# Reworked start-up of the first batch: constant fills of the query and key stacks, the first q/k projection, and the order of weight splits on the scalar, vector and pool engines

A Trainium2 kernel in raw Bass, reviewed for correctness before it was run.

## The reference

~~~python
import numpy as np
import jax
import jax.numpy as jnp
def _softmax(x, axis=-1):
    return jax.nn.softmax(x, axis=axis)
def _gelu(x):
    return jax.nn.gelu(x, approximate=True)
def _silu(x):
    return jax.nn.silu(x)
def _sigmoid(x):
    return jax.nn.sigmoid(x)
def _layernorm(x, axis=-1, eps=1e-05):
    m = jnp.mean(x, axis=axis, keepdims=True)
    v = jnp.var(x, axis=axis, keepdims=True)
    return (x - m) / jnp.sqrt(v + eps)
def _scatter_add(tgt, idx, src, axis=0):
    return tgt.at[idx].add(src)
def _segment_sum(src, seg, n):
    return jax.ops.segment_sum(src, seg, n)
kernel_name = 'mk_recurrent_d2_jaxref_r4_1934f0'
def setup_inputs(seed: int=0):
    np.random.seed(seed)
    _w = jnp.asarray
    def _L0_attn_setup():
        import jax, jax.numpy as jnp
        import numpy as np
        B, T, D_IN, D_OUT, NH = (4, 512, 256, 256, 16)
        HD = D_OUT // NH
        SCALE = 1.0 / float(np.sqrt(HD))
        key = jax.random.key(seed)
        k1, k2, k3 = jax.random.split(key, 3)
        x = jax.random.normal(k1, (B, T, D_IN), dtype=jnp.float32)
        w_qkv = jax.random.normal(k2, (3 * D_OUT, D_IN), dtype=jnp.float32) / np.sqrt(D_IN)
        w_out = jax.random.normal(k3, (D_OUT, D_OUT), dtype=jnp.float32) / np.sqrt(D_OUT)
        return {'x': x, 'w_qkv': w_qkv, 'w_out': w_out}
    _L0_attn_in = _L0_attn_setup()
    def _L0_ffn_setup():
        import jax, jax.numpy as jnp
        import numpy as np
        DIM = 256
        HIDDEN = 768
        SCALE = 1.0 / 127.0
        def _dequant(w_int, dtype):
            return w_int.astype(dtype) * jnp.asarray(SCALE, dtype)
        key = jax.random.key(seed)
        k_x, k_g, k_u, k_d = jax.random.split(key, 4)
        x = jax.random.normal(k_x, (4, 512, DIM), dtype=jnp.float32)
        w_gate = jax.random.randint(k_g, (HIDDEN, DIM), -127, 128, dtype=jnp.int32)
        w_up = jax.random.randint(k_u, (HIDDEN, DIM), -127, 128, dtype=jnp.int32)
        w_down = jax.random.randint(k_d, (DIM, HIDDEN), -127, 128, dtype=jnp.int32)
        return {'x': x, 'w_gate': w_gate, 'w_up': w_up, 'w_down': w_down}
    _L0_ffn_in = _L0_ffn_setup()
    def _L1_attn_setup():
        import jax, jax.numpy as jnp
        import numpy as np
        from jax import lax
        D_MODEL = 256
        SEQ_LEN = 2048
        ORDER = 2
        BATCH = 2
        def _hyena_fwd(x, in_proj_w, in_proj_b, short_w, short_b, fw1, fb1, fw2, fb2, fw3, fb3, out_w, out_b):
            B, L, C = x.shape
            proj = (x @ in_proj_w + in_proj_b).reshape(B, L, C, ORDER + 1)
            v = proj[..., 0]
            x_branches = [proj[..., i] for i in range(1, ORDER + 1)]
            vc = v.transpose(0, 2, 1)
            vc = lax.conv_general_dilated(vc, short_w, window_strides=(1,), padding=((1, 1),), feature_group_count=C, dimension_numbers=('NCH', 'OIH', 'NCH'))
            v = (vc + short_b[None, :, None]).transpose(0, 2, 1)
            pos = jnp.linspace(0.0, 1.0, L, dtype=x.dtype)[:, None]
            h = jax.nn.gelu(pos @ fw1 + fb1, approximate=False)
            h = jax.nn.gelu(h @ fw2 + fb2, approximate=False)
            coefs = (h @ fw3 + fb3).reshape(L, C, ORDER)
            n = 2 * L
            v_fft = jnp.fft.rfft(v, n=n, axis=1)
            output = v
            for i in range(ORDER):
                h_fft = jnp.fft.rfft(coefs[:, :, i], n=n, axis=0)
                conv = jnp.fft.irfft(v_fft * h_fft[None], n=n, axis=1)[:, :L, :]
                output = x_branches[i] * conv
            return output @ out_w + out_b
        key = jax.random.key(seed)
        ks = jax.random.split(key, 16)
        s = 0.02
        return {'x': jax.random.normal(ks[0], (BATCH, SEQ_LEN, D_MODEL), jnp.float32), 'in_proj_w': jax.random.normal(ks[1], (D_MODEL, D_MODEL * (ORDER + 1)), jnp.float32) * s, 'in_proj_b': jax.random.normal(ks[2], (D_MODEL * (ORDER + 1),), jnp.float32) * s, 'short_w': jax.random.normal(ks[3], (D_MODEL, 1, 3), jnp.float32) * 0.5, 'short_b': jax.random.normal(ks[4], (D_MODEL,), jnp.float32) * s, 'fw1': jax.random.normal(ks[5], (1, 64), jnp.float32) * 0.5, 'fb1': jax.random.normal(ks[6], (64,), jnp.float32) * s, 'fw2': jax.random.normal(ks[7], (64, 128), jnp.float32) * 0.1, 'fb2': jax.random.normal(ks[8], (128,), jnp.float32) * s, 'fw3': jax.random.normal(ks[9], (128, D_MODEL * ORDER), jnp.float32) * 0.05, 'fb3': jax.random.normal(ks[10], (D_MODEL * ORDER,), jnp.float32) * s, 'out_w': jax.random.normal(ks[11], (D_MODEL, D_MODEL), jnp.float32) * s, 'out_b': jax.random.normal(ks[12], (D_MODEL,), jnp.float32) * s}
    _L1_attn_in = _L1_attn_setup()
    def _L1_ffn_setup():
        import jax, jax.numpy as jnp
        import numpy as np
        B, S, D, DO = (4, 512, 256, 256)
        E, K = (20, 2)
        key = jax.random.key(seed)
        ks = jax.random.split(key, 6)
        sc_d = 1.0 / np.sqrt(D)
        sc_h = 1.0 / np.sqrt(D // 4)
        return {'x': jax.random.normal(ks[0], (B, S, D), jnp.float32), 'wg1': jax.random.normal(ks[1], (D, D // 4), jnp.float32) * sc_d, 'bg1': jnp.zeros((D // 4,), jnp.float32), 'wg2': jax.random.normal(ks[2], (D // 4, 2 * E), jnp.float32) * sc_h, 'bg2': jnp.zeros((2 * E,), jnp.float32), 'We': jax.random.normal(ks[3], (E, D, DO), jnp.float32) * sc_d, 'be': jnp.zeros((E, DO), jnp.float32)}
    _L1_ffn_in = _L1_ffn_setup()
    _d = {'L0_attn_x': _L0_attn_in['x'], 'L0_attn_w_qkv': _L0_attn_in['w_qkv'], 'L0_attn_w_out': _L0_attn_in['w_out'], 'L0_ffn_w_gate': _L0_ffn_in['w_gate'], 'L0_ffn_w_up': _L0_ffn_in['w_up'], 'L0_ffn_w_down': _L0_ffn_in['w_down'], 'L1_attn_in_proj_w': _L1_attn_in['in_proj_w'], 'L1_attn_in_proj_b': _L1_attn_in['in_proj_b'], 'L1_attn_short_w': _L1_attn_in['short_w'], 'L1_attn_short_b': _L1_attn_in['short_b'], 'L1_attn_fw1': _L1_attn_in['fw1'], 'L1_attn_fb1': _L1_attn_in['fb1'], 'L1_attn_fw2': _L1_attn_in['fw2'], 'L1_attn_fb2': _L1_attn_in['fb2'], 'L1_attn_fw3': _L1_attn_in['fw3'], 'L1_attn_fb3': _L1_attn_in['fb3'], 'L1_attn_out_w': _L1_attn_in['out_w'], 'L1_attn_out_b': _L1_attn_in['out_b'], 'L1_ffn_wg1': _L1_ffn_in['wg1'], 'L1_ffn_bg1': _L1_ffn_in['bg1'], 'L1_ffn_wg2': _L1_ffn_in['wg2'], 'L1_ffn_bg2': _L1_ffn_in['bg2'], 'L1_ffn_We': _L1_ffn_in['We'], 'L1_ffn_be': _L1_ffn_in['be']}
    _x0 = _d['L0_attn_x']
    _d['L0_attn_x'] = jax.random.normal(jax.random.fold_in(jax.random.key(seed), 1), (8, 512, 256), dtype=_x0.dtype)
    del _x0
    return _d
def reference(L0_attn_x, L0_attn_w_qkv, L0_attn_w_out, L0_ffn_w_gate, L0_ffn_w_up, L0_ffn_w_down, L1_attn_in_proj_w, L1_attn_in_proj_b, L1_attn_short_w, L1_attn_short_b, L1_attn_fw1, L1_attn_fb1, L1_attn_fw2, L1_attn_fb2, L1_attn_fw3, L1_attn_fb3, L1_attn_out_w, L1_attn_out_b, L1_ffn_wg1, L1_ffn_bg1, L1_ffn_wg2, L1_ffn_bg2, L1_ffn_We, L1_ffn_be):
    def _L0_attn_ref(x, w_qkv, w_out):
        import jax, jax.numpy as jnp
        import numpy as np
        B, T, D_IN, D_OUT, NH = (4, 512, 256, 256, 16)
        HD = D_OUT // NH
        SCALE = 1.0 / float(np.sqrt(HD))
        b, t, _ = x.shape
        qkv = jnp.einsum('btd,ed->bte', x, w_qkv)
        qkv = qkv.reshape(b, t, 3, NH, HD)
        q, k, v = jnp.moveaxis(qkv, 2, 0)
        scores = jnp.einsum('bqhd,bkhd->bhqk', q, k) * SCALE
        causal_bias = (1.0 - jnp.tril(jnp.ones((t, t), dtype=x.dtype))) * -10000.0
        scores = scores + causal_bias
        attn = jax.nn.softmax(scores, axis=-1)
        out = jnp.einsum('bhqk,bkhd->bqhd', attn, v)
        out = out.reshape(b, t, D_OUT)
        return jnp.einsum('btd,ed->bte', out, w_out)
    def _L0_ffn_ref(x, w_gate, w_up, w_down):
        import jax, jax.numpy as jnp
        import numpy as np
        DIM = 256
        HIDDEN = 768
        SCALE = 1.0 / 127.0
        def _dequant(w_int, dtype):
            return w_int.astype(dtype) * jnp.asarray(SCALE, dtype)
        wg = _dequant(w_gate, x.dtype)
        wu = _dequant(w_up, x.dtype)
        wd = _dequant(w_down, x.dtype)
        gate = jnp.einsum('bsd,hd->bsh', x, wg)
        up = jnp.einsum('bsd,hd->bsh', x, wu)
        h = jax.nn.silu(gate) * up
        return jnp.einsum('bsh,dh->bsd', h, wd)
    def _L1_attn_ref(x, in_proj_w, in_proj_b, short_w, short_b, fw1, fb1, fw2, fb2, fw3, fb3, out_w, out_b):
        import jax, jax.numpy as jnp
        import numpy as np
        from jax import lax
        D_MODEL = 256
        SEQ_LEN = 2048
        ORDER = 2
        BATCH = 2
        def _hyena_fwd(x, in_proj_w, in_proj_b, short_w, short_b, fw1, fb1, fw2, fb2, fw3, fb3, out_w, out_b):
            B, L, C = x.shape
            proj = (x @ in_proj_w + in_proj_b).reshape(B, L, C, ORDER + 1)
            v = proj[..., 0]
            x_branches = [proj[..., i] for i in range(1, ORDER + 1)]
            vc = v.transpose(0, 2, 1)
            vc = lax.conv_general_dilated(vc, short_w, window_strides=(1,), padding=((1, 1),), feature_group_count=C, dimension_numbers=('NCH', 'OIH', 'NCH'))
            v = (vc + short_b[None, :, None]).transpose(0, 2, 1)
            pos = jnp.linspace(0.0, 1.0, L, dtype=x.dtype)[:, None]
            h = jax.nn.gelu(pos @ fw1 + fb1, approximate=False)
            h = jax.nn.gelu(h @ fw2 + fb2, approximate=False)
            coefs = (h @ fw3 + fb3).reshape(L, C, ORDER)
            n = 2 * L
            v_fft = jnp.fft.rfft(v, n=n, axis=1)
            output = v
            for i in range(ORDER):
                h_fft = jnp.fft.rfft(coefs[:, :, i], n=n, axis=0)
                conv = jnp.fft.irfft(v_fft * h_fft[None], n=n, axis=1)[:, :L, :]
                output = x_branches[i] * conv
            return output @ out_w + out_b
        return _hyena_fwd(x, in_proj_w, in_proj_b, short_w, short_b, fw1, fb1, fw2, fb2, fw3, fb3, out_w, out_b)
    def _L1_ffn_ref(x, wg1, bg1, wg2, bg2, We, be):
        import jax, jax.numpy as jnp
        import numpy as np
        B, S, D, DO = (4, 512, 256, 256)
        E, K = (20, 2)
        Bv, Sv, Dv = x.shape
        xf = x.reshape(-1, Dv)
        h = jax.nn.gelu(xf @ wg1 + bg1, approximate=False)
        logits = (xf @ 0.0 + (h @ wg2 + bg2))[:, :E] if False else (h @ wg2 + bg2)[:, :E]
        probs = jax.nn.softmax(logits, axis=-1)
        top_vals, top_idx = jax.lax.top_k(probs, K)
        N = xf.shape[0]
        gates = jnp.zeros((N, E), xf.dtype).at[jnp.arange(N)[:, None], top_idx].set(top_vals)
        def body(y, eb):
            We_e, be_e, g_e = eb
            return (y + g_e[:, None] * (xf @ We_e + be_e), None)
        y0 = jnp.zeros((N, be.shape[-1]), xf.dtype)
        y, _ = jax.lax.scan(body, y0, (We, be, gates.T))
        return y.reshape(Bv, Sv, -1)
    x = L0_attn_x
    xn = _layernorm(x, axis=-1)
    s = _L0_attn_ref(xn, L0_attn_w_qkv, L0_attn_w_out)
    g = _silu(_L0_ffn_ref(xn, L0_ffn_w_gate, L0_ffn_w_up, L0_ffn_w_down))
    x = x + s * g
    xn = _layernorm(x, axis=-1)
    s = _L1_attn_ref(xn, L1_attn_in_proj_w, L1_attn_in_proj_b, L1_attn_short_w, L1_attn_short_b, L1_attn_fw1, L1_attn_fb1, L1_attn_fw2, L1_attn_fb2, L1_attn_fw3, L1_attn_fb3, L1_attn_out_w, L1_attn_out_b)
    g = _silu(_L1_ffn_ref(xn, L1_ffn_wg1, L1_ffn_bg1, L1_ffn_wg2, L1_ffn_bg2, L1_ffn_We, L1_ffn_be))
    x = x + s * g
    return x
_drawn_inputs = setup_inputs
def setup_inputs(seed=0):
    import zlib
    import numpy as np
    out = dict(_drawn_inputs(seed))
    spreads = {'L1_ffn_bg1': (0.0, 0.1), 'L1_ffn_bg2': (0.0, 0.1), 'L1_ffn_be': (0.0, 0.1)}
    factors = {}
    for name, (base, spread) in spreads.items():
        noise = np.random.default_rng([zlib.crc32(name.encode()), seed]).standard_normal(out[name].shape)
        drawn = base * np.exp(spread * noise) if base else spread * noise
        out[name] = jnp.asarray(drawn.astype(out[name].dtype))
    for name, factor in factors.items():
        out[name] = (out[name] * factor).astype(out[name].dtype)
    return out
~~~

## The kernel before

This version passed the check below.

Parts that the change does not touch are left out, as marked.

~~~python
import math
import numpy as np
import concourse.bass as bass
from concourse import mybir
from contextlib import ExitStack
F32 = mybir.dt.float32
F32R = mybir.dt.float32r
F16 = mybir.dt.float16
I32 = mybir.dt.int32
U32 = mybir.dt.uint32
ALU = mybir.AluOpType
ACT = mybir.ActivationFunctionType
AX = mybir.AxisListType
P = 128
B, T, C = 8, 512, 256
NT = T // P
CC = C // P
NH, HD = 16, 16
NG, GH = 4, 4
SCALE = 1.0 / math.sqrt(HD)
FF = 768
NF = FF // P
QSCALE = 1.0 / 127.0
EPS = 1e-5
MASK = -10000.0 / SCALE
KS = 96
HG = 64
NE, TOPK = 20, 2
NBLK = B * T * TOPK // P + NE
CAP = B * T
NROWS = NE * CAP
FQ = 512
NQ = FQ // P
HI, LO = 0, 1
EARLY = 3
FIRST_HALF = 3
ZW = 448
M0 = 64
PAIRS = ((HI, HI), (HI, LO), (LO, HI))
Q_PARTS, K_PARTS = zip(*PAIRS)
def at_least(eng, sem, value):
    if isinstance(value, int) and value <= 0:
        return
    eng.wait_ge(sem, value)
def program(nc, x, wqkvT, woutT, wguT, wdT, wg1, bg1, wg2, bg2, winT, bin_, short, wo2, bo2, fw1, fb1, fw2, fb2,
            fw3, fb3, We, be, ident_c, ramp_c, pos_c, dft_c, idft_c, out):
    x1_rows = nc.dram_tensor("x1_rows", (B, T, C), F32, kind="Internal").ap()
    xn2T_parts = nc.dram_tensor("xn2T_parts", (B, P, 2, CC, T), F32, kind="Internal").ap()
    qk_parts = nc.dram_tensor("qk_parts", (2, 2, P, 2, T), F32, kind="Internal").ap()
    slots_in = nc.dram_tensor("slots_in", (NROWS, C), F32, kind="Internal").ap()
    slots_out = nc.dram_tensor("slots_out", (NBLK * P, C), F32, kind="Internal").ap()
    ctx = ExitStack()
    with ctx:
        sem = lambda name: ctx.enter_context(nc.semaphore(name))
# ... lines 55 to 111 left out
        V = keep("V", [P, NT, NH, 2 * HD])
        G = keep("G", [P, NT, C])
# ... lines 114 to 164 left out
        HN = at("HN", [P, 2, 2, C], Wqkv_at)
# ... lines 166 to 178 left out
        HA = at("HA", [P, 2, 2, C], Wgu_at + size(Fwd.shape, F32))
        HB = at("HB", [P, 2, 2, C], Wd_at)
# ... lines 181 to 203 left out
        Z = at("Z", [P, 2, NQ, C], st_at)
# ... lines 205 to 207 left out
        AHEAD, RING, HALF = 12, 6, 3
# ... lines 209 to 231 left out
        EACH = 4
        e_in = [sem(f"e_in{n}") for n in range(NE // EACH)]
        E_IN = 16 * (CC + 1)
        PS = ctx.enter_context(nc.psum_tensor("PS", [P, 8, T], F32))
# ... lines 236 to 245 left out
        U = {n: sem("u_" + n) for n in """xT_in win_in inv_in wo_in edges vx_ps vx_sb conv0 conv tr v2_hi v2_lo vf_ps vf_sb
# ... lines 247 to 250 left out
        PLAN_STEPS = 25
        SPECTRUM_BANK = {(0, 0): 0, (0, 1): 4, (1, 0): 6, (1, 1): 7}
# ... lines 253 to 266 left out
        ND = 20
# ... lines 268 to 277 left out
        X_BANK = (4, 5, 0, 1)
# ... lines 279 to 320 left out
        def project_out(pe, b, last):
            pe.wait_ge(U["o_sb"], 2 * (b + 1))
            pe.wait_ge(U["v2_lo"], B if last else b + 2)
            if last:
                pe.wait_ge(U["s_sb"], 2 * b)
# ... lines 326 to 331 left out
        def projected(act, b, tiles):
            for m in tiles:
# ... lines 334 to 336 left out
                dst = vt[:, m, 1:T + 1] if m < 2 else x2_of(b, m - 2)
                act.activation(dst, PS[:, X_BANK[m] if b == 0 else m, :], ACT.Identity, bias=binc[:, m:m + 1]).then_inc(U["vx_sb"], 1)
        def first_tap(act, b):
            for m in range(CC):
                act.wait_ge(U["vx_sb"], 4 * b + m + 1)
                if m == 0:
                    at_least(act, U["tr"], b)
                    act.wait_ge(U["edges"], 2 if b > 0 else 1)
                act.activation(cv[:, 0, m, :], vt[:, m, 0:T], ACT.Identity, scale=shortc[:, m, 0:1],
                               bias=shortc[:, m, 3:4]).then_inc(U["conv0"], 1)
# ... lines 347 to 351 left out
        def transformed(act, b):
            for n in range(4):
# ... lines 354 to 356 left out
                act.activation(Vf[:, n // 2, 2 * (n % 2):2 * (n % 2) + 2, :].rearrange("p q c -> p (q c)"),
                               PS[:, n, :], ACT.Copy).then_inc(U["vf_sb"], 1)
        def short_filter(dve, b):
            for k in (1, 2):
                for m in range(CC):
# ... lines 362 to 366 left out
                    if k == 2:
                        dve.wait_ge(U["vx_sb"], 4 * b + 2)
                        dve.wait_ge(U["edges"], 2 if b > 0 else 1)
                    dve.scalar_tensor_tensor(out=cv[:, 2 - k, m, :], in0=vt[:, m, k:k + T],
                                             scalar=shortc[:, m, k:k + 1],
# ... lines 372 to 431 left out
        FILTER_PARTS = 7
        EARLY_PIECES = 8
# ... lines 434 to 439 left out
        def spectrum_of_both(dve):
            dve.wait_ge(h_fix, 2)
            flat = lambda ap: ap.rearrange("p q c -> p (q c)")
            for part in (HA, HB, HN):
                dve.scalar_tensor_tensor(out=flat(part[:, 1, :, :]), in0=flat(part[:, 0, :, :]),
                                         scalar=st_f[:, 0, T // 2:T // 2 + 1], in1=flat(part[:, 1, :, :]),
                                         op0=ALU.mult, op1=ALU.add).then_inc(h_fix, 1)
        def gated(dve, b):
            for m in range(CC):
                dve.wait_ge(U["y_ps"], 2 * b + m + 1)
# ... lines 450 to 452 left out
        def branch_out(dve, b, halves=range(2)):
            for n in halves:
# ... lines 455 to 457 left out
                dve.tensor_tensor(s2[:, bass.ds(NT * b + 2 * n, 2), :],
                                  PS[:, 4 + n, :].rearrange("p (t c) -> p t c", t=2),
                                  bo2b[:, :].unsqueeze(1).to_broadcast([P, 2, C]), ALU.add
                                  ).then_inc(U["s_sb"], 1)
        def next_rows_T(act, b):
            act.dma_start(f(xT[:, :, :, :]), xn2T_parts[b]).then_inc(U["xT_in"], 16)
        def pe_turn(pe, b):
            last = b == B - 1
            if not last:
                project(pe, b + 1)
            back_first(pe, b)
            if not last:
                transposes(pe, b + 1)
            if last:
                back_second_halves(pe, b)
            else:
                back_second(pe, b)
                forward(pe, b + 1)
            project_out(pe, b, last)
        qkv_in = sem("qkv_in"); ident_in = sem("ident_in"); gu_in = sem("gu_in"); d_in = sem("d_in"); g1_in = sem("g1_in")
        rest_in = sem("rest_in"); w_ms = sem("w_ms"); k_zero = sem("k_zero"); k_set = sem("k_set"); q_zero = sem("q_zero")
        v_ones = sem("v_ones"); qkv_hi = sem("qkv_hi"); qkv_lo = sem("qkv_lo"); g1_hi = sem("g1_hi"); g1_lo = sem("g1_lo")
        gu_sb = sem("gu_sb"); d_sb = sem("d_sb"); id16 = sem("id16")
        REST = 16 * 6
        names = """x_in ln_var ln_std ln_done tx xnT_hi xnT_lo qk_ps qk_hi qk_lo v_ps v_sb
            gu_ps silu_sb h32_sb h_hi h_lo h_lo_last down_ps g_sb ln2_var ln2_std ln2_done cnt counted counts_in ranked sent t2 xn2T_hi xn2T_lo hg_ps hg_sb
            lg_ps lg_in lge_sb x1_out xn2T_out xres_in unit maxed m_parts mt mrow_sb m_in st_ps
            exped masked pv ot_sb otr rinv_sb on_sb ont ont_0 ont_1 op y_sb x1_sb step spare_clear x1_half"""
        S = {n: sem("s_" + n) for n in names.split()}
        UNITS = ((3, (0, 1), 512), (3, (2, 3), 512), (2, (0, 1), 384), (2, (2, 3), 384),
                 (1, (0, 1, 2, 3), 256), (0, (0, 1, 2, 3), 128))
        NU = len(UNITS)
        BANK = (2, 0, 4, 6, 4, 6)
        PIECES = (((0, 0, 0),), ((1, 0, 512), (3, 384, 896)), ((2, 0, 1024),))
        WIDTH = (512, 512, 256)
        COL = {0: 0, 1: 512, 2: 1024, 3: 896}
        def slot_of(g, u):
            if g == 0:
                return 2 if u % 2 == 0 else 4
            return 2 * (((NU + 1) * g + u + 1) % 2)
        def scores_of_unit(slot, u):
# ... lines 499 to 509 left out
        STACKED = 16 * 7
        def up_to(b):
            return min(b, B) if isinstance(b, int) else b
        ROUTE_STEPS = 16
# ... lines 514 to 537 left out
        COUNT_BANK = (1, 3)
# ... lines 539 to 542 left out
        def attention_sync(sp):
# ... lines 544 to 546 left out
            def spill(b, pieces=range(4)):
# ... lines 548 to 550 left out
                for m, (src, n) in [(m, ((qhl, 0), (khl, 1))[m % 2]) for m in pieces]:
                    sp.wait_ge(S["qk_lo"], 4 * b + m + 1)
                    sp.dma_start(qk_parts[n, m // 2], f(src[:, m // 2, :, :])).then_inc(S["spilt"][m // 2], 16)
            def stack(b, g):
# ... lines 555 to 577 left out
            def rows_of_maxima(b, g):
                sp.wait_ge(S["mrow_sb"], NG * b + g + 1)
                sp.dma_start(f(qs[M0:M0 + 2, GH * g:GH * g + GH, :]), mrow[:, :]).then_inc(S["m_in"], 16)
            def clear_spare():
                sp.dma_start(slots_in.rearrange("(e r) d -> r e d", r=CAP)[0:P, :, :],
                             nothing[:, :].unsqueeze(1).to_broadcast([P, NE, C])).then_inc(S["spare_clear"], 16)
            def load_filter():
                sp.wait_ge(S["qk_ps"], 4 * B)
                sp.wait_ge(S["v_ps"], 2 * B)
                for dst, src in ((fw1s[:, :], fw1), (posr[:, :], pos_c), (fb1c[:, :], fb1), (fw2s[:, :], fw2),
# ... lines 588 to 624 left out
                    clear_spare()
            def load_weights():
                sp.dma_start(st_qkv[:, :, :], wqkvT.rearrange("(c p) n -> p c n", p=P)).then_inc(qkv_in, 16)
                sp.dma_start(ident[:, :], ident_c).then_inc(ident_in, 16)
                sp.dma_start(st_gu[:, :, :], wguT.rearrange("(c p) n -> p c n", p=P)).then_inc(gu_in, 16)
                sp.dma_start(st_d[:, :, :], wdT.rearrange("(c p) n -> p c n", p=P)).then_inc(d_in, 16)
                sp.dma_start(st_g1[:, :, :], wg1.rearrange("(c p) n -> p c n", p=P)).then_inc(g1_in, 16)
                sp.dma_start(Wout[:, :, :], woutT.rearrange("(c p) n -> p c n", p=P)).then_inc(rest_in, 16)
                sp.dma_start(Wg2[:, :], wg2).then_inc(rest_in, 16)
                sp.dma_start(bg1c[:, :], bg1).then_inc(rest_in, 16)
                sp.dma_start(bg2b[:, :], bg2.partition_broadcast(P)).then_inc(rest_in, 16)
                sp.dma_start(ramp[:, :], ramp_c.partition_broadcast(P)).then_inc(rest_in, 16)
                sp.dma_start(tile_col[:, :], ramp_c.rearrange("o p -> p o")).then_inc(rest_in, 16)
            load_x(0)
            load_weights()
            load_x(1)
            spill(0)
            for g in range(NG):
                sp.wait_ge(k_set, g + 1)
                sp.wait_ge(q_zero, g + 2)
                stack(0, g)
            sequence(0, first=True)
            with sp.Fori(1, B - 2) as b:
                sequence(b)
            sequence(B - 2, ahead=False)
            sp.wait_ge(S["xn2T_out"], 16 * (B - 2))
            sequence(B - 1, last=True, ahead=False)
            sp.wait_ge(S["xn2T_out"], 16 * (B - 1))
            load_convolution()
            sp.wait_ge(S["pv"], NG * B)
            load_experts(sp, 0)
            sp.wait_ge(e_in[0], 16)
            load_experts(sp, 1)
            sp.wait_ge(e_in[0], 32)
            store(B - 1)
            load_experts(sp, 2)
            sp.wait_ge(e_in[1], 16)
            load_experts(sp, 3)
# ... lines 663 to 673 left out
        def attention_tensor(pe):
# ... lines 675 to 681 left out
            def transposed_x(b):
                pe.wait_ge(S["ln_done"], NT * (b + 1))
                if not (isinstance(b, int) and b == 0):
                    pe.wait_ge(S["h32_sb"], NF * b - 1)
                for c in range(CC):
                    for t in range(NT):
                        last = pe.transpose(PS[:, 4 + c, P * t:P * t + P], xn[:, t, P * c:P * c + P], ident[:, :])
                last.then_inc(S["tx"], 1)
            def project_qk(b, tiles):
                for m in tiles:
                    if m == 0:
                        pe.wait_ge(S["xnT_hi"], b + 1)
                        pe.wait_ge(S["xnT_lo"], b + 1)
                        at_least(pe, S["g_sb"], 2 * b)
                    if m >= 2:
                        pe.wait_ge(S["qk_lo"], 4 * b + m - 1)
                    o = C * (m % 2) + P * (m // 2)
                    split_products(PS[:, m % 2, :],
                                   lambda i, c: Wqkv[:, i, c, o:o + P],
                                   lambda j, c: xnT[:, j, c, :]).then_inc(S["qk_ps"], 1)
            def project_v(b, tiles):
                for t in tiles:
                    if t == 0:
                        at_least(pe, S["exped"], 48 * b)
                    if t == 2:
                        at_least(pe, S["ot_sb"], NG * b)
                    last = split_products(PS[:, 6 + t // 2, C * (t % 2):C * (t % 2) + C],
                                          lambda i, c: xnT[:, i, c, P * t:P * t + P],
                                          lambda j, c: Wqkv[:, j, c, 2 * C:3 * C])
                    if t % 2:
                        last.then_inc(S["v_ps"], 1)
            def gate_up(b, tiles, halves=range(2)):
                for i in tiles:
                    bank = BANK[i]
                    gate_first = halves[0] == 0
                    if not gate_first:
                        assert i < 2
                    elif i == 0:
                        at_least(pe, S["maxed"], NU * NG * b)
                        pe.wait_ge(S["xnT_hi"], b + 1)
                        pe.wait_ge(S["xnT_lo"], b + 1)
                    elif i == 1:
                        at_least(pe, S["mrow_sb"], NG * b)
                        if isinstance(b, int) and b == 0:
                            pe.wait_ge(S["qk_lo"], 4)
                    elif i == 2:
                        at_least(pe, S["exped"], 48 * b)
# ... lines 729 to 738 left out
            def down(b, first):
                at_least(pe, S["ont_0"], b)
                at_least(pe, S["ont_1"], b)
                if isinstance(b, int) and b == 0:
                    pe.wait_ge(S["qk_lo"], 4)
                for n in range(2):
                    if n == 1 and not first:
# ... lines 746 to 812 left out
            def unit(b, g, u):
# ... lines 814 to 818 left out
                elif g == 0 and u == 1:
                    pe.wait_ge(S["xnT_lo"], up_to(b + 2))
                    pe.wait_ge(S["h32_sb"], NF * (b + 1))
                elif g == 1 and u == 0:
                    pe.wait_ge(S["qk_lo"], 4 * up_to(b + 2))
                    pe.wait_ge(S["g_sb"], 2 * (b + 1))
                    if isinstance(b, int) and b == B - 1:
# ... lines 826 to 850 left out
            def transposed_scores(b, g, j):
                hd = GH * g + j
                if hd == 0:
                    pe.wait_ge(S["xnT_lo"], up_to(b + 2))
                    pe.wait_ge(S["h32_sb"], NF * (b + 1))
                if j == 0:
# ... lines 857 to 878 left out
            SPECTRUM = {(NG, 1): (0, 0)}
            GATES = {(NG - 1, NU): ((0,), (0,)), (NG, 1): ((0,), (1,)), (NG, 2): ((1,), (0,)),
                     (NG, NU): ((1,), (1,))}
            COUNT_AT = (4, 5)
            TURNED_AT = (1, 3, 4, 5)
            VALUES_AT = {1: (0, 1), 5: (2,)}
# ... lines 885 to 941 left out
            def sequence(b, first=False, last=False):
# ... lines 943 to 945 left out
                if first:
                    pe.wait_ge(d_sb, 1)
                down(b, first)
                if first:
                    pe.wait_ge(w_ms, 3)
                    pe.wait_ge(id16, 1)
                unit(b, 0, 0)
# ... lines 953 to 970 left out
                attention(b, first, last)
                heads_as_rows(b, last)
                if not last:
                    project_v(b + 1, (2, 3))
                else:
                    filter_spectrum(0, 1)
                output_transposes(b)
                if not last:
                    gate_up(b + 1, (2,))
                if first:
                    pe.wait_ge(rest_in, REST)
                    pe.wait_ge(g1_lo, 1)
                project_out(b)
                if last:
                    filter_spectrum(1, 0)
                    filter_spectrum(1, 1)
            pe.wait_ge(ident_in, 16)
            transposed_x(0)
            pe.wait_ge(qkv_lo, 1)
            project_qk(0, range(4))
            pe.wait_ge(gu_sb, 1)
            gate_up(0, (0, 1))
            project_v(0, range(NT))
            gate_up(0, (2,))
            sequence(0, first=True)
            with pe.Fori(1, B - 1) as b:
                sequence(b)
            sequence(B - 1, last=True)
            pe.wait_ge(t_lo, 2)
            pe.wait_ge(h_sb, 1)
            project(pe, 0, (0, 1))
            route_transposes(B - 1)
            project(pe, 0, (2,))
            for c in range(CC):
                route_hidden(B - 1, B, c)
            route_logits(B - 1)
            project(pe, 0, (3,))
            transposes(pe, 0)
# ... lines 1009 to 1016 left out
        def attention_scalar(act):
            def split_x(b):
                act.wait_ge(S["tx"], b + 1)
                at_least(act, S["gu_ps"], 2 * NF * b)
                act.activation(xnT[:, HI, :, :], PS[:, 4:6, :], ACT.Copy).then_inc(S["xnT_hi"], 1)
            def split_qk(b):
                for m in range(4):
                    if m == 0:
                        at_least(act, S["on_sb"], NT * (b - 1))
                        at_least(act, S["ont"], b - 1)
                    act.wait_ge(S["qk_ps"], 4 * b + m + 1)
                    dst = khl if m % 2 else qhl
                    act.activation(dst[:, m // 2, HI, :], PS[:, m % 2, :], ACT.Copy).then_inc(S["qk_hi"], 1)
            def keep_v(b):
                for n in range(2):
                    act.wait_ge(S["v_ps"], 2 * b + n + 1)
                    if n == 0:
                        at_least(act, S["pv"], NG * b)
                    act.activation(V[:, 2 * n:2 * n + 2, :, 0:HD].rearrange("p t h d -> p (t h) d"),
                                   PS[:, 6 + n, :].rearrange("p (x d) -> p x d", d=HD), ACT.Copy
                                   ).then_inc(S["v_sb"], 1)
            def silu_of_gate(b, i):
                act.wait_ge(S["gu_ps"], 2 * NF * b + 2 * i + 1)
                if i == 0:
# ... lines 1041 to 1045 left out
                act.activation(sil[:, i % 2, :], PS[:, BANK[i], :], ACT.Silu, scale=QSCALE
                               ).then_inc(S["silu_sb"], 1)
            def hidden(b, i):
                act.wait_ge(S["h32_sb"], NF * b + i + 1)
                if i == 0:
                    at_least(act, S["down_ps"], 2 * b)
                act.activation(h[:, i, HI, :], h32[:, i % 2, :], ACT.Copy).then_inc(S["h_hi"], 1)
            def gate_of_output(b, first, last):
                if not last:
# ... lines 1055 to 1063 left out
            def split_x1(b):
                act.wait_ge(S["t2"], b + 1)
                act.wait_ge(S["op"], 2 * (b + 1))
                act.activation(xn2T[:, HI, :, :], PS[:, 2:4, :], ACT.Copy).then_inc(S["xn2T_hi"], 1)
            def route_hidden(b):
                act.wait_ge(S["hg_ps"], b + 1)
# ... lines 1070 to 1084 left out
            def keep_heads(b, g):
                act.wait_ge(S["pv"], NG * b + g + 1)
                if g == 0:
                    for half in S["spilt"]:
                        act.wait_ge(half, 32 * up_to(b + 2))
                act.activation(OT[:, g, :], PS[:, 7, :], ACT.Copy).then_inc(S["ot_sb"], 1)
            def attention(b, first, last):
                for s in range(1, NG + 2):
# ... lines 1093 to 1109 left out
            def filter_high():
                act.wait_ge(f_cf, 1)
                act.activation(v2[:, HI, :, :], Zf[:, :, :], ACT.Copy).then_inc(f_hi, 1)
            def spectrum_imaginary(half):
                act.wait_ge(f_ps, 5 + 2 * half)
                act.activation(HB[:, half, :, :].rearrange("p a c -> p (a c)"), PS[:, SPECTRUM_BANK[half, 1], :],
                               ACT.Copy).then_inc(h_sb, 1)
            def spectrum_real(half):
                act.wait_ge(f_ps, 4 + 2 * half)
                for dst in (HA, HN):
                    act.activation(dst[:, half, :, :].rearrange("p a c -> p (a c)"),
                                   PS[:, SPECTRUM_BANK[half, 0], :], ACT.Copy).then_inc(h_sb, 1)
            def split_output(b):
                act.wait_ge(S["ont"], b + 1)
                at_least(act, S["xn2T_out"], 16 * b)
                at_least(act, S["hg_ps"], b)
                act.activation(OnT[:, 0, :], PS[:, 0, :], ACT.Copy).then_inc(S["ont_0"], 1)
            def sequence(b, first=False, last=False):
                for i in range(EARLY, NF):
# ... lines 1129 to 1131 left out
                if last:
                    act.wait_ge(m_in, 16 * 8)
                    act.activation(Fwd[:, HI, :, :], st_f[:, :, :], ACT.Copy).then_inc(t_hi, 1)
                if last:
                    filter_hidden()
                if not last:
                    split_qk(b + 1)
                if not first:
                    route_hidden(b - 1)
                if last:
                    filter_high()
                attention(b, first, last)
                if not last:
                    hidden(b + 1, 0)
                    hidden(b + 1, 1)
                    keep_v(b + 1)
                if last:
                    act.wait_ge(U["win_in"], 16 * 3)
                    act.activation(Win[:, HI, :, :], st_win[:, :, :], ACT.Copy).then_inc(t_hi, 1)
                    spectrum_imaginary(0)
                split_output(b)
                if not last:
                    silu_of_gate(b + 1, 2)
                    hidden(b + 1, 2)
            act.wait_ge(qkv_in, 16)
            act.activation(Wqkv[:, HI, :, :], st_qkv[:, :, :], ACT.Copy).then_inc(qkv_hi, 1)
            split_x(0)
            act.wait_ge(d_in, 16)
            act.activation(Wd[:, :, :], st_d[:, :, :], ACT.Copy).then_inc(d_sb, 1)
            split_qk(0)
            act.wait_ge(g1_in, 16)
            act.activation(Wg1[:, HI, :, :], st_g1[:, :, :], ACT.Copy).then_inc(g1_hi, 1)
            act.wait_ge(ident_in, 16)
            act.activation(ident16[:, :], ident[:, :], ACT.Copy).then_inc(id16, 1)
            for i in range(EARLY):
                if i == 0:
                    act.wait_ge(gu_sb, 1)
                    act.wait_ge(qkv_lo, 1)
                    act.wait_ge(g1_lo, 1)
                silu_of_gate(0, i)
                hidden(0, i)
            act.wait_ge(v_ones, 1)
            act.wait_ge(rest_in, REST)
            keep_v(0)
            sequence(0, first=True)
            with act.Fori(1, B - 1) as b:
                sequence(b)
            sequence(B - 1, last=True)
            spectrum_real(1)
            spectrum_imaginary(1)
            projected(act, 0, (0, 1))
            first_tap(act, 0)
            act.activation(idle_a[:, :], neghalf[:, 0:1], ACT.Gelu)
            split_x1(B - 1)
            projected(act, 0, (2,))
            route_hidden(B - 1)
            route_exps(B - 1)
            projected(act, 0, (3,))
            split_v_high(act, 0)
            transformed(act, 0)
        def attention_vector(dve):
            NORM_X = (xin, stats, mv, veps, rstd, xn, "ln_var", "ln_std", "ln_done")
            NORM_X1 = (xres, stats2, mv2, veps2, rstd2, xn2, "ln2_var", "ln2_std", "ln2_done")
            def norm_stats(b, norm):
                src, st, _, _, _, _, var_sem, _, _ = norm
                if norm is NORM_X:
                    dve.wait_ge(S["x_in"], 16 * (b + 1))
                else:
                    dve.wait_ge(S["x1_sb"], b + 1)
                for t in range(NT):
# ... lines 1202 to 1224 left out
            def split_x(b):
                dve.wait_ge(S["xnT_hi"], b + 1)
                dve.tensor_tensor(xnT[:, LO, :, :], PS[:, 4:6, :], f(xnT[:, HI, :, :]), ALU.subtract
                                  ).then_inc(S["xnT_lo"], 1)
            def split_qk(b, tiles):
                for m in tiles:
                    dve.wait_ge(S["qk_hi"], 4 * b + m + 1)
                    dst = khl if m % 2 else qhl
                    dve.tensor_tensor(dst[:, m // 2, LO, :], PS[:, m % 2, :], f(dst[:, m // 2, HI, :]),
                                      ALU.subtract).then_inc(S["qk_lo"], 1)
            def gated(b, i):
                dve.wait_ge(S["gu_ps"], 2 * NF * b + 2 * i + 2)
                dve.wait_ge(S["silu_sb"], NF * b + i + 1)
# ... lines 1238 to 1256 left out
            def route_choice(b, part):
# ... lines 1258 to 1276 left out
                if part == 3:
                    for k in range(TOPK):
                        route_step(dve, b, 10 + k, dve.tensor_tensor(
                            onehot[:, k, :, :], ramp[:, 0:NE].unsqueeze(1).to_broadcast([P, NT, NE]),
                            chf[:, :, k].unsqueeze(2).to_broadcast([P, NT, NE]), ALU.is_equal), wait=k > 0)
                    dve.tensor_tensor(cnt[:, :, :], onehot[:, 0, :, :], onehot[:, 1, :, :], ALU.add
                                      ).then_inc(S["cnt"], 1)
# ... lines 1284 to 1301 left out
            def rows_of_maxima(b, g):
                slot = slot_of(g, NU)
                dve.wait_ge(S["mt"], NG * b + g + 1)
                at_least(dve, S["m_in"], 16 * (NG * b + g))
                dve.tensor_copy(mrow[:, :], PS[0:2 * GH * NT, slot, 0:P]).then_inc(S["mrow_sb"], 1)
            def filter_rows():
                dve.wait_ge(f_ps, 3)
# ... lines 1309 to 1439 left out
            def block_tables():
# ... lines 1441 to 1481 left out
                assert tables + 2 == made[0]
                assert tables == PLAN_STEPS
                dve.wait_ge(r_ps, 1)
                dve.tensor_scalar(block_expert[:, :], PS[:, 4, 0:NBLK], float(NE - 1), None, ALU.min
                                  ).then_inc(r_tab, 1)
                dve.tensor_copy(block_row[:, :], PS[:, 4, 128:128 + NBLK]).then_inc(r_tab, 1)
            def clear_queries(g):
                dve.memset(f(qs[:, GH * g:GH * g + GH, :]), 0.0).then_inc(q_zero, 1)
            dve.memset(nothing[:, :], 0.0).then_inc(q_zero, 1)
            clear_queries(0)
            clear_queries(1)
            norm(0, NORM_X)
            dve.wait_ge(qkv_hi, 1)
            dve.tensor_tensor(Wqkv[:, LO, :, :], st_qkv[:, :, :], f(Wqkv[:, HI, :, :]), ALU.subtract
                              ).then_inc(qkv_lo, 1)
            split_x(0)
            dve.wait_ge(gu_in, 16)
            dve.tensor_copy(Wgu[:, :, :], st_gu[:, :, :]).then_inc(gu_sb, 1)
            split_qk(0, (0,))
            clear_queries(2)
            split_qk(0, (1,))
            clear_queries(3)
            split_qk(0, (2, 3))
            dve.wait_ge(g1_hi, 1)
            dve.tensor_tensor(Wg1[:, LO, :, :], st_g1[:, :, :], f(Wg1[:, HI, :, :]), ALU.subtract
                              ).then_inc(g1_lo, 1)
            for i in range(EARLY):
                gated(0, i)
            norm(1, NORM_X)
            dve.wait_ge(rest_in, REST)
            dve.tensor_scalar(first_row[:, :], ramp[:, 0:NE], float(CAP), None, ALU.mult)
            dve.tensor_scalar(next_row[:, :], ramp[:, 0:NE], float(CAP), None, ALU.mult)
            sequence(0, first=True)
            with dve.Fori(1, B - 2) as b:
                sequence(b)
            sequence(B - 2, ahead=False)
            sequence(B - 1, last=True, ahead=False)
            norm_variance(B - 1, NORM_X1)
            norm_rows(B - 1, NORM_X1)
            short_filter(dve, 0)
            split_x1(B - 1)
            route_logits(B - 1)
            for part in range(4):
                route_choice(B - 1, part)
            for part in range(2):
                ranks(dve, B - 1, 3, part)
            split_v_low(dve, 0)
            block_tables()
        def attention_gpsimd(pool):
            def power(b, ve, rs, var_sem, std_sem):
                pool.wait_ge(S[var_sem], 3 * b + 3)
                pool.tensor_tensor(rs[:, :], ve[:, :], neghalf[:, :], ALU.pow).then_inc(S[std_sem], 1)
# ... lines 1534 to 1537 left out
            def masks(b, ahead):
                for g in range(NG):
                    if g == NG - 1 and ahead:
                        power(b + 2, veps, rstd, "ln_var", "ln_std")
                    for j in range(GH):
                        pool.wait_ge(S["exped"], 48 * b + 3 * (GH * g + j + 1))
                        pool.tensor_tensor(idle_p[:, GH * g + j:GH * g + j + 1], neghalf[:, 0:1],
                                           neghalf[:, 0:1], ALU.mult)
# ... lines 1546 to 1552 left out
            def sequence(b, first=False, last=False, ahead=True):
# ... lines 1554 to 1557 left out
                if last:
                    pool.wait_ge(t_hi, 1)
                    pool.tensor_tensor(Fwd[:, LO, :, :], st_f[:, :, :], f(Fwd[:, HI, :, :]), ALU.subtract
                                       ).then_inc(t_lo, 1)
                masks(b, ahead)
                if last:
                    pool.memset(vt[:, :, 0:1], 0.0)
                    pool.memset(vt[:, :, T + 1:T + 2], 0.0).then_inc(U["edges"], 1)
                    pool.wait_ge(S["ln_done"], NT * B)
                    pool.memset(ones[:, :], 1.0).then_inc(r_pool, 1)
                if not first:
                    pool.wait_ge(S["spare_clear"], 16)
                    pool.wait_ge(S["ranked"], b)
                    pool.wait_ge(S["ln2_done"], NT * b)
                    pool.tensor_tensor(idle_v[:, 1:2], neghalf[:, 0:1], neghalf[:, 0:1], ALU.mult)
                    for k in range(2):
                        send(pool, 0, k)
                if not last:
                    hidden_low(b + 1, 0)
                    hidden_low(b + 1, 1)
                if not first:
                    for t in range(1, NT):
                        for k in range(2):
                            send(pool, t, k)
                if not last:
                    hidden_low(b + 1, 2)
            pool.memset(neghalf[:, :], -0.5)
            pool.memset(mask16[:, :], 0.0).then_inc(w_ms, 1)
            pool.memset(ones16[:, :], 1.0).then_inc(w_ms, 1)
            pool.wait_ge(w_ms, 2)
            pool.affine_select(out=before[:, :], in_=ones16[:, :], compare_op=ALU.is_gt, fill=0.0, base=0,
                               pattern=[[1, P]], channel_multiplier=-1)
            pool.affine_select(out=mask16[:, :], in_=mask16[:, :], compare_op=ALU.is_ge, fill=MASK, base=0,
                               pattern=[[-1, P]], channel_multiplier=1).then_inc(w_ms, 1)
            for g in range(NG):
                if g == 2:
                    power(0, veps, rstd, "ln_var", "ln_std")
                pool.memset(f(ks[:, GH * g:GH * g + GH, :]), 0.0).then_inc(k_zero, 1)
            pool.memset(V[:, :, :, :], 1.0).then_inc(v_ones, 1)
            pool.wait_ge(k_zero, NG)
            pool.wait_ge(v_ones, 1)
            for g in range(NG):
                pool.memset(f(ks[M0:M0 + 2, GH * g:GH * g + GH, :]), 1.0).then_inc(k_set, 1)
            pool.wait_ge(k_set, NG)
            for i in range(EARLY):
                hidden_low(0, i)
            power(1, veps, rstd, "ln_var", "ln_std")
            sequence(0, first=True)
            with pool.Fori(1, B - 2) as b:
                sequence(b)
            sequence(B - 2, ahead=False)
            sequence(B - 1, last=True, ahead=False)
            pool.wait_ge(t_hi, 2)
            pool.tensor_tensor(Win[:, LO, :, :], st_win[:, :, :], f(Win[:, HI, :, :]), ALU.subtract
                               ).then_inc(t_lo, 1)
            power(B - 1, veps2, rstd2, "ln2_var", "ln2_std")
            pool.wait_ge(S["ranked"], B)
            pool.wait_ge(S["ln2_done"], NT * B)
            pool.tensor_tensor(idle_v[:, 1:2], neghalf[:, 0:1], neghalf[:, 0:1], ALU.mult)
            for t in range(NT):
                for k in range(TOPK):
                    send(pool, t, k)
        xb_in = [sem(f"xb_in{h_}") for h_ in range(AHEAD // HALF)]
        yb_out = [sem(f"yb_out{h_}") for h_ in range(2)]
        transposed = sem("e_tr_of")
        NI = NBLK // RING
        POS_PARTS = 8
# ... lines 1625 to 1659 left out
        W = {n: sem("e_" + n + "_of") for n in "xT out kept".split()}
# ... lines 1661 to 1723 left out
        def experts_scalar(act):
            def turn(i, last=False):
                for u in range(RING):
                    act.wait_ge(transposed, RING * i + u + 1)
                    at_least(act, W["out"], RING * (i - 1) + u + 1)
                    act.activation(xbT[:, u, :, :].rearrange("p c k -> p (c k)"), PS[:, u % HALF, 0:C],
                                   ACT.Copy).then_inc(W["xT"], 1)
                    if u % HALF == HALF - 1 and RING * i + u >= RING - 1:
                        store(RING * i + u - HALF)
# ... lines 1733 to 1780 left out
        X = {n: sem("x_" + n) for n in "idle prem acc_sb sg_sb prod out_sb".split()}
# ... lines 1782 to 1951 left out
def kernel(**inputs):
# ... lines 1953 to 1978 left out
    args = {name: nc.dram_tensor(name, v.shape, mybir.dt.from_np(v.dtype), kind="ExternalInput").ap()
            for name, v in arrays.items()}
    args["out"] = nc.dram_tensor("out", (B, T, C), F32, kind="ExternalOutput").ap()
# ... lines 1982 to 1984 left out
~~~

## The change

The change shortens the prologue before batch 0's attention. The key stack is filled with ones in one pass, since the query rows that face the unused key rows are zero. Two of the four query clears move to the scalar engine while it waits for weights. The first q/k projection starts as soon as the high parts exist and takes the low parts as they arrive. The down weights and the router weights are handled later, and V before them, in the order in which the tensor engine needs them.

~~~diff
--- before.py
+++ after.py
@@ -474,9 +474,9 @@
                 back_second(pe, b)
                 forward(pe, b + 1)
             project_out(pe, b, last)
         qkv_in = sem("qkv_in"); ident_in = sem("ident_in"); gu_in = sem("gu_in"); d_in = sem("d_in"); g1_in = sem("g1_in")
-        rest_in = sem("rest_in"); w_ms = sem("w_ms"); k_zero = sem("k_zero"); k_set = sem("k_set"); q_zero = sem("q_zero")
+        rest_in = sem("rest_in"); w_ms = sem("w_ms"); k_ones = sem("k_ones"); q_zero = sem("q_zero"); q_cleared = sem("q_cleared")
         v_ones = sem("v_ones"); qkv_hi = sem("qkv_hi"); qkv_lo = sem("qkv_lo"); g1_hi = sem("g1_hi"); g1_lo = sem("g1_lo")
         gu_sb = sem("gu_sb"); d_sb = sem("d_sb"); id16 = sem("id16")
         REST = 16 * 6
         names = """x_in ln_var ln_std ln_done tx xnT_hi xnT_lo qk_ps qk_hi qk_lo v_ps v_sb
@@ -639,10 +639,13 @@
             load_weights()
             load_x(1)
             spill(0)
             for g in range(NG):
-                sp.wait_ge(k_set, g + 1)
-                sp.wait_ge(q_zero, g + 2)
+                sp.wait_ge(k_ones, g + 1)
+                if g < 2:
+                    sp.wait_ge(q_zero, g + 2)
+                else:
+                    sp.wait_ge(q_cleared, g - 1)
                 stack(0, g)
             sequence(0, first=True)
             with sp.Fori(1, B - 2) as b:
                 sequence(b)
@@ -698,8 +701,26 @@
                     o = C * (m % 2) + P * (m // 2)
                     split_products(PS[:, m % 2, :],
                                    lambda i, c: Wqkv[:, i, c, o:o + P],
                                    lambda j, c: xnT[:, j, c, :]).then_inc(S["qk_ps"], 1)
+            def project_qk_first(m):
+                o = C * (m % 2) + P * (m // 2)
+                if m >= 2:
+                    pe.wait_ge(S["qk_lo"], m - 1)
+                n = 0
+                for i, j in ((HI, HI), (LO, HI), (HI, LO)):
+                    if m == 0 and i == j:
+                        pe.wait_ge(S["xnT_hi"], 1)
+                        pe.wait_ge(qkv_hi, 1)
+                    if m == 0 and i == LO:
+                        pe.wait_ge(qkv_lo, 1)
+                    if m == 0 and j == LO:
+                        pe.wait_ge(S["xnT_lo"], 1)
+                    for c in range(CC):
+                        last = pe.matmul(PS[:, m % 2, :], Wqkv[:, i, c, o:o + P], xnT[:, j, c, :],
+                                         start=n == 0, stop=n == 5)
+                        n += 1
+                last.then_inc(S["qk_ps"], 1)
             def project_v(b, tiles):
                 for t in tiles:
                     if t == 0:
                         at_least(pe, S["exped"], 48 * b)
@@ -985,10 +1006,10 @@
                     filter_spectrum(1, 0)
                     filter_spectrum(1, 1)
             pe.wait_ge(ident_in, 16)
             transposed_x(0)
-            pe.wait_ge(qkv_lo, 1)
-            project_qk(0, range(4))
+            for m in range(4):
+                project_qk_first(m)
             pe.wait_ge(gu_sb, 1)
             gate_up(0, (0, 1))
             project_v(0, range(NT))
             gate_up(0, (2,))
@@ -1152,28 +1173,34 @@
                 split_output(b)
                 if not last:
                     silu_of_gate(b + 1, 2)
                     hidden(b + 1, 2)
+            act.wait_ge(q_zero, 1)
+            for g in (2, 3):
+                act.activation(qs[:, GH * g:GH * g + GH, :].rearrange("p h t -> p (h t)"),
+                               nothing[0:KS, 0:1].to_broadcast([KS, GH * T]), ACT.Copy).then_inc(q_cleared, 1)
             act.wait_ge(qkv_in, 16)
             act.activation(Wqkv[:, HI, :, :], st_qkv[:, :, :], ACT.Copy).then_inc(qkv_hi, 1)
             split_x(0)
-            act.wait_ge(d_in, 16)
-            act.activation(Wd[:, :, :], st_d[:, :, :], ACT.Copy).then_inc(d_sb, 1)
             split_qk(0)
+            for i in range(EARLY):
+                if i == 0:
+                    act.wait_ge(gu_sb, 1)
+                    act.wait_ge(qkv_lo, 1)
+                if i == 2:
+                    act.wait_ge(v_ones, 1)
+                    keep_v(0)
+                    act.wait_ge(d_in, 16)
+                    act.activation(Wd[:, :, :], st_d[:, :, :], ACT.Copy).then_inc(d_sb, 1)
+                    act.wait_ge(d_sb, 1)
+                silu_of_gate(0, i)
+                hidden(0, i)
             act.wait_ge(g1_in, 16)
             act.activation(Wg1[:, HI, :, :], st_g1[:, :, :], ACT.Copy).then_inc(g1_hi, 1)
             act.wait_ge(ident_in, 16)
             act.activation(ident16[:, :], ident[:, :], ACT.Copy).then_inc(id16, 1)
-            for i in range(EARLY):
-                if i == 0:
-                    act.wait_ge(gu_sb, 1)
-                    act.wait_ge(qkv_lo, 1)
-                    act.wait_ge(g1_lo, 1)
-                silu_of_gate(0, i)
-                hidden(0, i)
-            act.wait_ge(v_ones, 1)
+            act.wait_ge(g1_lo, 1)
             act.wait_ge(rest_in, REST)
-            keep_v(0)
             sequence(0, first=True)
             with act.Fori(1, B - 1) as b:
                 sequence(b)
             sequence(B - 1, last=True)
@@ -1496,18 +1523,14 @@
                               ).then_inc(qkv_lo, 1)
             split_x(0)
             dve.wait_ge(gu_in, 16)
             dve.tensor_copy(Wgu[:, :, :], st_gu[:, :, :]).then_inc(gu_sb, 1)
-            split_qk(0, (0,))
-            clear_queries(2)
-            split_qk(0, (1,))
-            clear_queries(3)
-            split_qk(0, (2, 3))
+            split_qk(0, range(4))
+            for i in range(EARLY):
+                gated(0, i)
             dve.wait_ge(g1_hi, 1)
             dve.tensor_tensor(Wg1[:, LO, :, :], st_g1[:, :, :], f(Wg1[:, HI, :, :]), ALU.subtract
                               ).then_inc(g1_lo, 1)
-            for i in range(EARLY):
-                gated(0, i)
             norm(1, NORM_X)
             dve.wait_ge(rest_in, REST)
             dve.tensor_scalar(first_row[:, :], ramp[:, 0:NE], float(CAP), None, ALU.mult)
             dve.tensor_scalar(next_row[:, :], ramp[:, 0:NE], float(CAP), None, ALU.mult)
@@ -1580,26 +1603,26 @@
                         for k in range(2):
                             send(pool, t, k)
                 if not last:
                     hidden_low(b + 1, 2)
+            def keys_of_ones(g):
+                pool.memset(f(ks[:, GH * g:GH * g + GH, :]), 1.0).then_inc(k_ones, 1)
             pool.memset(neghalf[:, :], -0.5)
+            keys_of_ones(0)
+            keys_of_ones(1)
+            pool.wait_ge(k_ones, 2)
+            power(0, veps, rstd, "ln_var", "ln_std")
+            pool.wait_ge(S["ln_done"], NT)
+            keys_of_ones(2)
+            keys_of_ones(3)
+            pool.memset(V[:, :, :, :], 1.0).then_inc(v_ones, 1)
             pool.memset(mask16[:, :], 0.0).then_inc(w_ms, 1)
             pool.memset(ones16[:, :], 1.0).then_inc(w_ms, 1)
             pool.wait_ge(w_ms, 2)
             pool.affine_select(out=before[:, :], in_=ones16[:, :], compare_op=ALU.is_gt, fill=0.0, base=0,
                                pattern=[[1, P]], channel_multiplier=-1)
             pool.affine_select(out=mask16[:, :], in_=mask16[:, :], compare_op=ALU.is_ge, fill=MASK, base=0,
                                pattern=[[-1, P]], channel_multiplier=1).then_inc(w_ms, 1)
-            for g in range(NG):
-                if g == 2:
-                    power(0, veps, rstd, "ln_var", "ln_std")
-                pool.memset(f(ks[:, GH * g:GH * g + GH, :]), 0.0).then_inc(k_zero, 1)
-            pool.memset(V[:, :, :, :], 1.0).then_inc(v_ones, 1)
-            pool.wait_ge(k_zero, NG)
-            pool.wait_ge(v_ones, 1)
-            for g in range(NG):
-                pool.memset(f(ks[M0:M0 + 2, GH * g:GH * g + GH, :]), 1.0).then_inc(k_set, 1)
-            pool.wait_ge(k_set, NG)
             for i in range(EARLY):
                 hidden_low(0, i)
             power(1, veps, rstd, "ln_var", "ln_std")
             sequence(0, first=True)
~~~

## The check

The check is the build for the chip, then a run in the instruction-level simulator with its race detector on. The run must end, and the outputs must be finite and agree with the reference within bounds. The ways it can end:

A. it passes
B. a data race: two accesses to the same memory (SBUF, PSUM or DRAM) that nothing orders, a PSUM bank conflict among them
C. a semaphore race: a wait that different increments can meet, or an increment or clear that is not ordered with a wait and can change what the wait sees
D. deadlock or hang: instructions wait on each other for ever, whether the build finds the cycle, the simulator stops, or the run times out
E. NaN or inf turns up in an output or on the way
F. wrong values: finite, but they differ from the reference by more than the check allows
G. a read of memory that was never written or still holds another tile's data, or an access out of bounds
H. the build refuses the kernel: no space, an operand or instruction that the hardware rules do not allow, or a check of the builder such as low-precision accumulation
I. the chip stops the program with an error

## The review, before the run

**Key fill.** `ks` used to be zero except rows 64 and 65; now every row of its 96 is 1.0 before the stack DMAs land. An unused key row contributes `qs * 1`. `qs` is cleared over all 96 partitions and then receives only the stacked parts and `qs[M0:M0+2]`. Unused rows give 0*1 = 0, and rows 64 and 65 still meet ones. The stack body is not shown, but its three product pairs of 16 rows fill 48 rows below `M0 = 64`.

**Counts for the stack DMAs.**
- `k_ones` gets four Pool increments in group order; SP waits for `g + 1`.
- `q_zero` gets three from DVE (`nothing`, groups 0 and 1); SP waits for 2 and 3.
- `q_cleared` gets two from ACT; SP waits for `g - 1`, which is 1 and 2.

Each semaphore has one incrementing engine. Later writes of `qs[M0:M0+2]` are SP DMAs issued after these waits.

**ACT clear.** It reads `nothing` after `act.wait_ge(q_zero, 1)`, and DVE's first increment is that memset. The input is [96, 1] broadcast to [96, 2048]; the output is 4 × 512 = 2048 contiguous columns. Groups 2 and 3 are disjoint from DVE's groups.

**First projection.** The order is HI·HI, LO·HI, HI·LO, two chunks each: six matmuls, `start` at n = 0 and `stop` at n = 5. At m = 0 the waits are `xnT_hi` and `qkv_hi`, then `qkv_lo`, then `xnT_lo`; later m inherit them. Banks 0 and 1 are reused at m = 2 and 3 after `qk_lo` ≥ 1 and ≥ 2, as before. By the time PE writes banks 4 and 5 in `gate_up(0, (2,))`, it has waited for `xnT_lo`. Only the summation order for batch 0 changes.

**Pool.** `power(0)` reads `neghalf`; `pool.wait_ge(k_ones, 2)` follows that memset in Pool order and covers it. The wait for `ln_done` ≥ 4 needs only DVE's `norm(0)`, whose `ln_std` Pool has already supplied. `w_ms` still reaches 3 and `before` still precedes the third increment.

**Cycles.**
- ACT reaches `keep_v(0)` before tile 2. It needs `v_ps` = 2 from `project_v(0)`, which PE runs before `gate_up(0, (2,))` and which waits on nothing at b = 0.
- `v_ones` needs Pool's fills and, ahead of them, the wait for `ln_done` ≥ 4.
- DVE's `gated(0, 2)` needs `silu_sb` ≥ 3 and `gu_ps` ≥ 6, both independent of `g1_hi`.
- ACT then issues `g1_hi`, DVE issues `g1_lo`, and ACT waits for it before `sequence(0)`.
- PE waits for `d_sb` and `id16` in its sequence, after ACT has no further dependence on that point. No cycle found.

**Least trusted: staging overlap.** The old guard before tile 0 waited for `gu_sb`, `qkv_lo` and `g1_lo`, which implies that `sil`, `h32` or `h` lies over the staging buffers. The allocations are not shown. Sizes per partition are `st_qkv` 6 KiB, `st_gu` 12, `st_d` 6, `st_g1` 1; and `sil` 4, `h32` 4, `h` 4 per tile.

If both lists are laid out in order from one base, `sil`, `h32`, `h[0]` and `h[1]` cover 0–16 KiB, which is only `st_qkv` and `st_gu`. `h[2]` covers 16–20 KiB and reaches `st_d` at 18. `st_g1` at 24 falls in `h[4]`. The new guards match this: `gu_sb` and `qkv_lo` at tile 0, `d_sb` at tile 2, `g1_lo` before `sequence(0)`, which writes tiles 3 to 5. Pool's low part of tile 2 follows `h_hi` ≥ 3, after the `Wd` copy. Another layout with `st_d` or `st_g1` under tiles 0 or 1 would race.

**Other residue.** A hidden use of `k_zero` or `k_set` would be a name error, and a hidden wait for `q_zero` above 3 would hang; neither has a visible reason to exist. The semaphore total stays the same. `V` is written after `v_ones`, and the `rest_in` wait still precedes `sequence(0)`.

Chances: A 84%, B 6%, C 1%, D 3%, E 1%, F 2%, G 1%, H 2%, I 0%.

Forecast: A.

## The result

The version passed the check. It also gave the right result on a Trainium2 chip.

## An earlier try

An earlier version of this change failed with a data race:

~~~text
RaceCondition: Single-core race (core 0)
READ(neghalf_92) without proper synchronization with prior op WRITE(neghalf_92) which is Pool instruction #5, but this READ is only synchronized with Pool instructions through #4.
Prior Instruction I-11858 :  PL Memset out=[dt.float32@neghalf_92_set:[[4, 128], [1, 4]]] mode=Const constant=3204448256 
Current Instruction I-11862 :  PL TensorTensor wait:S[s_ln_var]>=3 out=[dt.float32@rstd_111_set:[[4, 128], [1, 4]]] in=[dt.float32@veps_110_set:[[4, 128], [1, 4]], dt.float32@neghalf_92_set:[[4, 128], [1, 4]]] op=AluOpType.pow  update:S[s_ln_std]++1
~~~

From that version to this one:

~~~diff
--- before.py
+++ after.py
@@ -1603,18 +1603,19 @@
                         for k in range(2):
                             send(pool, t, k)
                 if not last:
                     hidden_low(b + 1, 2)
             def keys_of_ones(g):
                 pool.memset(f(ks[:, GH * g:GH * g + GH, :]), 1.0).then_inc(k_ones, 1)
             pool.memset(neghalf[:, :], -0.5)
             keys_of_ones(0)
             keys_of_ones(1)
+            pool.wait_ge(k_ones, 2)
             power(0, veps, rstd, "ln_var", "ln_std")
             pool.wait_ge(S["ln_done"], NT)
             keys_of_ones(2)
             keys_of_ones(3)
             pool.memset(V[:, :, :, :], 1.0).then_inc(v_ones, 1)
             pool.memset(mask16[:, :], 0.0).then_inc(w_ms, 1)
             pool.memset(ones16[:, :], 1.0).then_inc(w_ms, 1)
             pool.wait_ge(w_ms, 2)
             pool.affine_select(out=before[:, :], in_=ones16[:, :], compare_op=ALU.is_gt, fill=0.0, base=0,
~~~

## Which parts matter

Each of these was run through the same check:

- the change without its part at lines 1159 to 1175 (from `act.wait_ge(d_in, 16)`) of the kernel before: deadlocked ("DeadlockException: Deadlock detected! / simulate(): machine quiescent with 53 timeline(s) still parked — deadlock: /   core 0 I-11875: parked on SemWait { wait: SyncWait { sync_type: semaphore, id: 173, ant_name: Some("s_h_hi"), wait_mode: sem_ge_imm, wait_value: Some(1), wait_reg: None }, receive_overhead_ns: 35 }")

## Why

The version passed the check and gave the right result on a chip. Two places are decided by runs; the others rest on reading.

**`neghalf` on Pool.** `power` reads `neghalf` in `pool.tensor_tensor(rs[:, :], ve[:, :], neghalf[:, :], ALU.pow)`. In the kernel before, `power(0, ...)` stood after `pool.wait_ge(w_ms, 2)`. The memset of `neghalf` precedes both increments of `w_ms` in Pool order, so that wait covered it.

The change moves `power(0)` ahead of the `w_ms` fills and loses that cover. The earlier try had nothing in its place, and the race detector refused the read: "only synchronized with Pool instructions through #4", while the memset was #5. In this version `pool.wait_ge(k_ones, 2)` waits for two fills issued after the memset. That one line separates the two versions.

**The order of ACT against DVE.** DVE now runs `gated(0, i)` for all three early tiles before `dve.wait_ge(g1_hi, 1)` and the increment of `g1_lo`. `gated` waits for `silu_sb`, at value 1 for tile 0.

The old ACT order had guards at tile 0 that included `act.wait_ge(g1_lo, 1)`, ahead of `silu_of_gate(0, 0)`. With that old order and the new DVE order, ACT waits for `g1_lo` before it gives `silu_sb`, and DVE waits for `silu_sb` before it gives `g1_lo`. The run without the ACT part deadlocked.

The message shows a waiter on `s_h_hi` ≥ 1. ACT's `hidden(0, 0)` would give that, and it stands behind the `g1_lo` wait, so this waiter is a victim of the cycle. It is probably Pool's `hidden_low(0, 0)`, whose body is not printed.

In this version ACT finishes three tiles, then gives `g1_hi`, and only then waits for `g1_lo`.

**`keep_v(0)` before tile 2.** It needs `v_ps` up to 2. PE issues `project_v(0, range(NT))` before `gate_up(0, (2,))`, and at batch 0 the waits on `exped` and `ot_sb` are for 0 and drop out. `v_ones` comes from Pool after `ln_done` ≥ 4, and Pool has issued `power(0)` before that wait. By reading, the other order on Pool would leave DVE's norm without `ln_std`. Not run.

**Keys of ones.** The unused rows of `ks` now hold 1, so the zeros in `qs` alone keep those rows out of the scores. SP waits for `k_ones` at 1 to 4, `q_zero` at 2 and 3, and `q_cleared` at 1 and 2 before the stack DMAs of groups 0 to 3. Each of these semaphores has one engine that increments it. Without the waits a fill could land on stacked rows. Not run.

**First projection.** The operands of each pair are waited for before their first use at m = 0: `xnT_hi` and `qkv_hi`, then `qkv_lo`, then `xnT_lo`. Banks 0 and 1 are reused only after `S["qk_lo"]` reaches 1 and 2. The six products are those of `PAIRS` in another order.

**Staging buffers.** ACT waits for `d_sb` before tile 2 and for `g1_lo` before `sequence(0)`. A wait by ACT on its own copy makes sense if tile 2 overwrites `st_d`. The allocations are not printed and no run drops either guard by itself (the run without the ACT part restores the whole old order and deadlocks), so the pass shows that these guards suffice for the check, not that each is needed.

## On a chip

This version also gave the right result on a Trainium2 chip. The Trainium skill's GPSIMD Engine Reference warns of Pool reads of partitions that a different core wrote just before; here memset and `pow` cover the same 128 partitions, so whether a chip would have gone wrong without the `k_ones` wait is open (not run). Whether the start-up became faster is not shown.

## The review in hindsight

The forecast was right, and two of its steps are the ones the runs later decided. "`pool.wait_ge(k_ones, 2)` follows that memset in Pool order and covers it" closes exactly the race of the earlier try. "DVE's `gated(0, 2)` needs `silu_sb` ≥ 3 and `gu_ps` ≥ 6, both independent of `g1_hi`", together with ACT giving `g1_hi` before it waits for `g1_lo`, rules out the cycle that appears when ACT keeps its old order.

One weakness: the review treated these as settled in passing and did not say how little would break them. It did not say that the DVE reorder deadlocks against the old ACT order, though the removed `act.wait_ge(g1_lo, 1)` at tile 0 is printed. Its least trust went to the staging overlap, a sound choice given the missing allocations; the passing run covers that place, but no run drops a guard there by itself.

## What to carry to other kernels

When an instruction is moved earlier on its engine, list the waits it used to stand behind and check what each of them ordered, even when it was there for another purpose. Here a Pool read of what an earlier Pool instruction wrote needed a wait to satisfy the race detector, although both stand on the same queue. When two engines exchange results both ways, check their orders together: moving a hand-over on one engine alone can close a cycle, and the parked wait that the tool prints may be a victim rather than a member of it.
